# Order of the stripe-1 adjacency loads, the x load and the first channel-mean step at the start of each graph

A Trainium2 kernel in raw Bass, reviewed for correctness before it was run.

## The reference

~~~python
import numpy as np
import jax
import jax.numpy as jnp
def _softmax(x, axis=-1):
    return jax.nn.softmax(x, axis=axis)
def _gelu(x):
    return jax.nn.gelu(x, approximate=True)
def _silu(x):
    return jax.nn.silu(x)
def _sigmoid(x):
    return jax.nn.sigmoid(x)
def _layernorm(x, axis=-1, eps=1e-05):
    m = jnp.mean(x, axis=axis, keepdims=True)
    v = jnp.var(x, axis=axis, keepdims=True)
    return (x - m) / jnp.sqrt(v + eps)
def _scatter_add(tgt, idx, src, axis=0):
    return tgt.at[idx].add(src)
def _segment_sum(src, seg, n):
    return jax.ops.segment_sum(src, seg, n)
kernel_name = 'mk_adj_resnorm_d4_adj_r2_531361'
def setup_inputs(seed: int=0):
    np.random.seed(seed)
    _w = jnp.asarray
    def _rec_inputs():
        import jax
        import jax.numpy as jnp
        _gk = jax.random.key(seed)
        x = -0.000929 + 1 * jax.random.normal(jax.random.fold_in(_gk, 1), (8, 2048, 64), jnp.float32)
        _a = jax.random.bernoulli(jax.random.fold_in(_gk, 2), 0.000976562, (8, 2048, 2048))
        _a = jnp.logical_or(_a, jnp.eye(2048, dtype=bool))
        _af = _a.astype(jnp.float32)
        _af = _af * jax.random.uniform(jax.random.fold_in(_gk, 3), (8, 2048, 2048), jnp.float32, 0.05, 1)
        adj = _af
        _nm = jnp.ones((8, 2048), dtype=bool)
        nodemask = jnp.where(_nm, 1.0, 0.0).astype(jnp.float32)
        return (x, adj, nodemask)
    x, adj, nodemask = _rec_inputs()
    def _L0_gnn_setup():
        import jax, jax.numpy as jnp
        import numpy as np
        B, N, C, R = (4, 2048, 64, 16)
        EPS = 1e-12
        key = jax.random.key(seed)
        k_x, k_w, k_u = jax.random.split(key, 3)
        x = jax.random.normal(k_x, (B, N, C), dtype=jnp.float32)
        W = jax.random.uniform(k_w, (B, N, N), dtype=jnp.float32)
        U = 0.01 * jax.random.normal(k_u, (N, R), dtype=jnp.float32)
        w_scale = jnp.asarray(1.0, dtype=jnp.float32)
        return {'x': x, 'W': W, 'U': U, 'w_scale': w_scale}
    _L0_gnn_all = _L0_gnn_setup()
    _L0_gnn_in = {k: v for k, v in _L0_gnn_all.items() if k in ('U', 'w_scale')}
    del _L0_gnn_all
    def _L1_gnn_setup():
        import jax, jax.numpy as jnp
        import numpy as np
        NORM = 1.0
        def _glorot(key, shape):
            fan_in, fan_out = shape
            lim = float(np.sqrt(6.0 / (fan_in + fan_out)))
            return jax.random.uniform(key, shape, jnp.float32, -lim, lim)
        def _gcn_layer(h, adj, W, b):
            msg = h @ W + b
            agg = jnp.einsum('bij,bjd->bid', adj, msg) / NORM
            return jax.nn.relu(agg)
        key = jax.random.key(seed)
        ks = jax.random.split(key, 12)
        B, N = (8, 1024)
        latent, hidden, out_dim = (64, 128, 64)
        inp = {'latent_features': jax.random.normal(ks[0], (B, N, latent), jnp.float32), 'adjacency_matrix': jax.random.uniform(ks[1], (B, N, N), jnp.float32), 'node_mask': jnp.ones((B, N, 1), jnp.float32), 'W0': _glorot(ks[2], (latent, hidden)), 'b0': jnp.zeros((hidden,), jnp.float32), 'W1': _glorot(ks[3], (hidden, hidden)), 'b1': jnp.zeros((hidden,), jnp.float32), 'W2': _glorot(ks[4], (hidden, hidden)), 'b2': jnp.zeros((hidden,), jnp.float32), 'Wout': _glorot(ks[5], (hidden, out_dim)), 'bout': jnp.zeros((out_dim,), jnp.float32)}
        return inp
    _L1_gnn_all = _L1_gnn_setup()
    _L1_gnn_in = {k: v for k, v in _L1_gnn_all.items() if k in ('W0', 'b0', 'W1', 'b1', 'W2', 'b2', 'Wout', 'bout')}
    del _L1_gnn_all
    def _L2_gnn_setup():
        import jax, jax.numpy as jnp
        import numpy as np
        B, N, F_IN, F_OUT = (128, 256, 64, 64)
        key = jax.random.key(seed)
        k1, k2, k3, k4 = jax.random.split(key, 4)
        stdv = 1.0 / np.sqrt(F_OUT)
        inp = jax.random.normal(k1, (B, N, F_IN), dtype=jnp.float32)
        adj = jax.random.uniform(k2, (B, N, N), dtype=jnp.float32)
        weight = jax.random.uniform(k3, (F_IN, F_OUT), minval=-stdv, maxval=stdv, dtype=jnp.float32)
        bias = jax.random.uniform(k4, (F_OUT,), minval=-stdv, maxval=stdv, dtype=jnp.float32)
        return {'input': inp, 'adj': adj, 'weight': weight, 'bias': bias}
    _L2_gnn_all = _L2_gnn_setup()
    _L2_gnn_in = {k: v for k, v in _L2_gnn_all.items() if k in ('weight', 'bias')}
    del _L2_gnn_all
    def _L3_gnn_setup():
        import jax, jax.numpy as jnp
        import numpy as np
        B, N, D_IN, D_OUT = (16, 1024, 64, 64)
        BN_EPS = 1e-05
        key = jax.random.key(seed)
        k_x, k_adj, k_len, k_w = jax.random.split(key, 4)
        x = jax.random.normal(k_x, (B, N, D_IN), dtype=jnp.float32)
        adj_matrix = jax.random.uniform(k_adj, (B, N, N), dtype=jnp.float32)
        lengths = jax.random.randint(k_len, (B,), N // 2, N + 1)
        mask = (jnp.arange(N)[None, :] < lengths[:, None]).astype(jnp.float32)
        weight = jax.random.normal(k_w, (D_IN, D_OUT), dtype=jnp.float32) * np.sqrt(2.0 / (D_IN + D_OUT))
        bias = jnp.zeros((D_OUT,), dtype=jnp.float32)
        gamma = jnp.ones((D_OUT,), dtype=jnp.float32)
        beta = jnp.zeros((D_OUT,), dtype=jnp.float32)
        return {'x': x, 'adj_matrix': adj_matrix, 'mask': mask, 'weight': weight, 'bias': bias, 'gamma': gamma, 'beta': beta}
    _L3_gnn_all = _L3_gnn_setup()
    _L3_gnn_in = {k: v for k, v in _L3_gnn_all.items() if k in ('weight', 'bias', 'gamma', 'beta')}
    del _L3_gnn_all
    return {'x': x, 'adj': adj, 'nodemask': nodemask, 'L0_gnn_U': _L0_gnn_in['U'], 'L0_gnn_w_scale': _L0_gnn_in['w_scale'], 'L1_gnn_W0': _L1_gnn_in['W0'], 'L1_gnn_b0': _L1_gnn_in['b0'], 'L1_gnn_W1': _L1_gnn_in['W1'], 'L1_gnn_b1': _L1_gnn_in['b1'], 'L1_gnn_W2': _L1_gnn_in['W2'], 'L1_gnn_b2': _L1_gnn_in['b2'], 'L1_gnn_Wout': _L1_gnn_in['Wout'], 'L1_gnn_bout': _L1_gnn_in['bout'], 'L2_gnn_weight': _L2_gnn_in['weight'], 'L2_gnn_bias': _L2_gnn_in['bias'], 'L3_gnn_weight': _L3_gnn_in['weight'], 'L3_gnn_bias': _L3_gnn_in['bias'], 'L3_gnn_gamma': _L3_gnn_in['gamma'], 'L3_gnn_beta': _L3_gnn_in['beta']}
def reference(x, adj, nodemask, L0_gnn_U, L0_gnn_w_scale, L1_gnn_W0, L1_gnn_b0, L1_gnn_W1, L1_gnn_b1, L1_gnn_W2, L1_gnn_b2, L1_gnn_Wout, L1_gnn_bout, L2_gnn_weight, L2_gnn_bias, L3_gnn_weight, L3_gnn_bias, L3_gnn_gamma, L3_gnn_beta):
    import jax
    import jax.numpy as jnp
    def _L0_gnn_ref(x, W, U, w_scale):
        import jax, jax.numpy as jnp
        import numpy as np
        B, N, C, R = (4, 2048, 64, 16)
        EPS = 1e-12
        Ws = 0.5 * (W + jnp.swapaxes(W, -1, -2))
        A = jax.nn.sigmoid(U @ U.T)
        K = Ws * A[None, :, :]
        deg = jnp.maximum(K.sum(axis=-1), EPS)
        d = jax.lax.rsqrt(deg)
        K = K * d[:, :, None] * d[:, None, :]
        return w_scale * jnp.einsum('bnm,bmc->bnc', K, x)
    def _L1_gnn_ref(latent_features, adjacency_matrix, node_mask, W0, b0, W1, b1, W2, b2, Wout, bout):
        import jax, jax.numpy as jnp
        import numpy as np
        NORM = 1.0
        def _glorot(key, shape):
            fan_in, fan_out = shape
            lim = float(np.sqrt(6.0 / (fan_in + fan_out)))
            return jax.random.uniform(key, shape, jnp.float32, -lim, lim)
        def _gcn_layer(h, adj, W, b):
            msg = h @ W + b
            agg = jnp.einsum('bij,bjd->bid', adj, msg) / NORM
            return jax.nn.relu(agg)
        h = _gcn_layer(latent_features, adjacency_matrix, W0, b0)
        h = _gcn_layer(h, adjacency_matrix, W1, b1)
        h = _gcn_layer(h, adjacency_matrix, W2, b2)
        return (h @ Wout + bout) * node_mask
    def _L2_gnn_ref(input, adj, weight, bias):
        import jax, jax.numpy as jnp
        import numpy as np
        B, N, F_IN, F_OUT = (128, 256, 64, 64)
        support = jnp.einsum('bnf,fo->bno', input, weight)
        out = jnp.einsum('bmn,bmo->bno', adj, support)
        return out + bias
    def _L3_gnn_ref(x, adj_matrix, mask, weight, bias, gamma, beta):
        import jax, jax.numpy as jnp
        import numpy as np
        B, N, D_IN, D_OUT = (16, 1024, 64, 64)
        BN_EPS = 1e-05
        y = jnp.matmul(adj_matrix, x) + x
        y = jnp.matmul(y, weight) + bias
        norm = jnp.linalg.norm(y, axis=2, keepdims=True)
        y = y / jnp.maximum(norm, 1e-12)
        m = mask[..., None]
        cnt = jnp.sum(mask)
        mean = jnp.sum(y * m, axis=(0, 1)) / cnt
        var = jnp.sum((y - mean) ** 2 * m, axis=(0, 1)) / cnt
        y = ((y - mean) / jnp.sqrt(var + BN_EPS) * gamma + beta) * m
        return jax.nn.relu(y)
    x = _layernorm(x + _L0_gnn_ref(x, adj, L0_gnn_U, L0_gnn_w_scale), axis=-1)
    x = _layernorm(x + _L1_gnn_ref(x, adj, nodemask[..., None], L1_gnn_W0, L1_gnn_b0, L1_gnn_W1, L1_gnn_b1, L1_gnn_W2, L1_gnn_b2, L1_gnn_Wout, L1_gnn_bout), axis=-1)
    x = _layernorm(x + _L2_gnn_ref(x, adj, L2_gnn_weight, L2_gnn_bias), axis=-1)
    x = _layernorm(x + _L3_gnn_ref(x, adj, nodemask, L3_gnn_weight, L3_gnn_bias, L3_gnn_gamma, L3_gnn_beta), axis=-1)
    return x
_drawn_inputs = setup_inputs
def setup_inputs(seed=0):
    import zlib
    import numpy as np
    out = dict(_drawn_inputs(seed))
    spreads = {'L1_gnn_b0': (0.0, 0.1),
     'L1_gnn_b1': (0.0, 0.1),
     'L1_gnn_b2': (0.0, 0.1),
     'L1_gnn_bout': (0.0, 0.1),
     'L3_gnn_bias': (0.0, 0.711),
     'L3_gnn_gamma': (1.0, 0.2),
     'L3_gnn_beta': (0.0, 0.1)}
    factors = {'L0_gnn_U': 64.0}
    for name, (base, spread) in spreads.items():
        noise = np.random.default_rng([zlib.crc32(name.encode()), seed]).standard_normal(out[name].shape)
        drawn = base * np.exp(spread * noise) if base else spread * noise
        out[name] = jnp.asarray(drawn.astype(out[name].dtype))
    for name, factor in factors.items():
        out[name] = (out[name] * factor).astype(out[name].dtype)
    return out
~~~

## The kernel before

This version passed the check below.

Parts that the change does not touch are left out, as marked.

~~~python
import concourse.bass as bass
from concourse import mybir
from contextlib import ExitStack
F32 = mybir.dt.float32
F16 = mybir.dt.float16
BF16 = mybir.dt.bfloat16
ALU = mybir.AluOpType
ACT = mybir.ActivationFunctionType
AX = mybir.AxisListType
P = 128
B, N, C, H = 8, 2048, 64, 128
T = N // P
TP = T // 2
W = 512
HALF = T // 2
Q = N // W
TQ = W // P
R = 16
NC_ = T * C
LAYERS = 3
LN_EPS = 1e-5
DEG_EPS = 1e-12
BN_EPS = 1e-5
NORM_FLOOR = 1e-12
def build(nc, x_in, adj, mask_in, ut, wscale, w0, w1, w2, wout, l2w, l3w, b0, b1, b2, bout, l2b, l3b,
          gamma, beta, ident_in, fold_in, pick_in, out):
    ctx = ExitStack()
    with ctx:
        def sb(name, shape, dt=F32):
            return ctx.enter_context(nc.sbuf_tensor(name, shape, dt))
        def sem(name):
            return ctx.enter_context(nc.semaphore(name))
        def sems(name, n):
            return [sem(f"{name}{i}") for i in range(n)]
        y_all = nc.dram_tensor("y_all", (B, P, NC_), F32).ap()
        x3_all = nc.dram_tensor("x3_all", (B, P, NC_), F32).ap()
# ... lines 37 to 82 left out
        acc = ctx.enter_context(nc.psum_tensor("acc", [P, Q, W], F32))
        side = ctx.enter_context(nc.psum_tensor("side", [P, 2, 2, W], F32))
# ... lines 85 to 93 left out
        x_in_done = sem("x_in_done")
        turned = sems("turned", Q)
        uu_done = sems("uu_done", Q)
        at_hi = sems("at_hi", Q)
        at_lo = sems("at_lo", Q)
        row_used = sems("row_used", Q)
        gated = sems("gated", Q)
        k_done = sems("k_done", Q)
# ... lines 102 to 123 left out
        y_masked = sem("y_masked")
        y_summed = sem("y_summed")
        y_shift = sem("y_shift")
        y_diff = sem("y_diff")
        y_diff2 = sem("y_diff2")
        y_diff2m = sem("y_diff2m")
        y_stats = sem("y_stats")
        e_sum = sem("e_sum")
        res_step = sem("res_step")
        res_done = sem("res_done")
        cent_sum = sem("cent_sum")
        cent_mean = sem("cent_mean")
        cent_x = sem("cent_x")
        e_sq = sem("e_sq")
        e_var = sem("e_var")
        e_veps = sem("e_veps")
        e_inverse = sem("e_inverse")
        e_newton = sem("e_newton")
        e_rstd = sem("e_rstd")
        e_x = sem("e_x")
        x_hi = sem("x_hi")
        x_lo = sem("x_lo")
        y_bias = sem("y_bias")
        y_sq = sem("y_sq")
        y_var = sem("y_var")
        y_floor = sem("y_floor")
        y_rstd = sem("y_rstd")
        y_done = sem("y_done")
        y_out = sem("y_out")
        x3_out = sem("x3_out")
        fy_in = sems("fy_in", B)
        fx_in = sems("fx_in", B)
        f_dve = sem("f_dve")
        sums_ready = sem("sums_ready")
        sums_mm = sem("sums_mm")
        var_inverse = sem("var_inverse")
        var_root = sem("var_root")
        shift_ready = sem("shift_ready")
        z_scaled = sem("z_scaled")
        z_shifted = sem("z_shifted")
        z_masked = sem("z_masked")
        z_step = sem("z_step")
        z_mean = sem("z_mean")
        z_centred = sem("z_centred")
        z_sq = sem("z_sq")
        z_var = sem("z_var")
        z_inverse = sem("z_inverse")
        z_root = sem("z_root")
        z_newton = sem("z_newton")
        z_out = sem("z_out")
        f_out = sem("f_out")
        csum = part[:, 0, :]
        all_ones = w2s
        EPI = 3
        HC = HALF * C
        def half(ap, h):
            return ap[:, h * HC:(h + 1) * HC]
        def tiles(ap, h):
            return half(ap, h).rearrange("p (t c) -> p t c", c=C)
        def spread(ap, h):
            return ap[:, h * HALF:(h + 1) * HALF].unsqueeze(2).broadcast_to([P, HALF, C])
        def over_tiles(ap, n, w):
            return ap.unsqueeze(1).broadcast_to([P, n, w])
        def at_q(part_, i, q):
            return at[:, part_, bass.ds(i, 1), q * W:(q + 1) * W].rearrange("p a w -> p (a w)")
        def natural(e, h):
            bank = acc[:, h, :] if e == 3 else turn[:, h, :]
            return bank.rearrange("p (t c) -> p t c", c=C)
        def ring_block(s, q):
            return row_ring[:, q, :] if s == 0 else col_ring[:, q, :, :].rearrange("p t c -> p (t c)")
        PRODS = Q - 1 + Q
        N_CONSTS = 6 + 6 + 2 + 5 + 1 + 1
        W0_STEP = 8
        U_STEPS = W0_STEP + 3 * 4 + 3
        MEANS, INVERSE, ROOT, NEWTON = [9 * C + k * 2 * T for k in range(4)]
        OPEN = 1
        OPEN_K = 2
        def start_at_one(eng, *opened):
            for s in opened:
                eng.sem_inc(s, OPEN)
        block = ctx.enter_context(nc.Block())
        @block.sync
        def _(sp):
            def blocks(b, i, col_free, row_free):
                for q in range(Q):
                    for free, count in col_free:
                        sp.wait_ge(free[q], count)
                    sp.dma_start(col_ring[:, q, :, :],
                                 adj[bass.ds(b, 1), q * W:(q + 1) * W, bass.ds(i * P, P)]
                                 .rearrange("a (t p) c -> p (a t) c", p=P)).then_inc(col_in[q], 16)
                    for free, count in row_free:
                        sp.wait_ge(free[q], count)
                    sp.dma_start(row_ring[:, q, :], row_block(b, i, q)).then_inc(row_in[q], 16)
            def row_block(b, i, q):
                return adj[bass.ds(b, 1), bass.ds(i * P, P), q * W:(q + 1) * W].rearrange("a p c -> p (a c)")
            for dst, src in ((ident, ident_in), (fold, fold_in), (w1s, w1), (w2s, w2), (wouts, wout), (mask, mask_in)):
                sp.dma_start(dst[:, :], src).then_inc(consts_in, 16)
            for h in range(2):
                sp.dma_start(w0s[h * C:(h + 1) * C, :], w0).then_inc(consts_in, 16)
                sp.dma_start(l2ws[h * C:(h + 1) * C, :], l2w).then_inc(consts_in, 16)
                sp.dma_start(l3ws[h * C:(h + 1) * C, :], l3w).then_inc(consts_in, 16)
            for n, v in enumerate((b1, b2)):
                sp.dma_start(bias[:, n, :], v.partition_broadcast(P)).then_inc(consts_in, 16)
            for n, v in enumerate((bout, l2b, l3b, gamma, beta)):
                sp.dma_start(cbias[:, n, :], v.partition_broadcast(P)).then_inc(consts_in, 16)
            sp.dma_start(wsc[:, :], wscale.partition_broadcast(P)).then_inc(consts_in, 16)
            sp.dma_start(w0row, w0[C - 1, :].partition_broadcast(P)).then_inc(consts_in, 16)
            with sp.Fori(0, B) as b:
                last = [(row_lo, b * T + OPEN)]
                blocks(b, 0, last, last)
                sp.wait_ge(x3_out, (b + 1) * 16)
                sp.wait_ge(x_lo, b * 6 + OPEN)
                sp.dma_start(x[:, :], x_in[bass.ds(b, 1), :, :].rearrange("a p n -> p (a n)")).then_inc(x_in_done, 16)
                with sp.Fori(1, T) as i:
                    blocks(b, i, [(turned, b * T + i + OPEN)], [(row_used, b * T + i + OPEN)])
                for s in range(2):
                    for q in range(Q):
                        sp.wait_ge((row_used if s == 0 else turned)[q], (b + 1) * T + OPEN)
                        sp.dma_start(ring_block(s, q), row_block(b, s, q)).then_inc((row_in if s == 0 else col_in)[q], 16)
                with sp.Fori(1, TP) as jj:
                    for s in range(2):
                        for q in range(Q):
                            sp.wait_ge(row_lo[q], b * T + jj * 2 + s - 1 + OPEN)
                            sp.dma_start(ring_block(s, q), row_block(b, jj * 2 + s, q))\
                              .then_inc((row_in if s == 0 else col_in)[q], 16)
            yf = at[:, 0, 0:8, :].rearrange("p a n -> p (a n)").bitcast(F32)
            xf = at[:, 0, 8:16, :].rearrange("p a n -> p (a n)").bitcast(F32)
            sp.wait_ge(y_out, 16 * (B + 1))
            sp.wait_ge(x3_out, 16 * (B + 1))
            sp.wait_ge(at_used, B * T + T)
            for b in range(B):
                sp.dma_start(yf[:, b * NC_:(b + 1) * NC_], y_all[b]).then_inc(fy_in[b], 16)
            for b in range(B):
                sp.dma_start(xf[:, b * NC_:(b + 1) * NC_], x3_all[b]).then_inc(fx_in[b], 16)
            for b in range(B):
                sp.wait_ge(z_out, b + 1)
                sp.dma_start(out[b], xf[:, b * NC_:(b + 1) * NC_]).then_inc(f_out, 16)
            sp.wait_ge(f_out, 16 * B)
        @block.tensor
        def _(pe):
            def unit(b, i, q):
                n = b * T + i
                pe.wait_ge(col_in[q], (b * (T + TP) + i + 1) * 16)
                before, more = (q + 2) % Q, int(q >= 2)
                pe.wait_ge(at_lo[before], n + more + OPEN)
                for t in range(TQ):
                    mm = nc.tensor.transpose(turn[:, q % 2, t * P:(t + 1) * P], col_ring[:, q, t, :], ident[:, :])
                mm.then_inc(turned[q], 1)
                pe.wait_ge(gated[before], n + more + OPEN)
                nc.tensor.matmul(uu[:, q % 2, :], ul[:, bass.ds(i * P, P)], ur[:, q * W:(q + 1) * W],
                                 start=True, stop=True).then_inc(uu_done[q], 1)
            def k_product(n, s, q, first=False, last=False):
                pe.wait_ge(v_done, n + 1)
                mm = nc.tensor.matmul(acc[0:C, q, :], v[:, s, :], k_slot[:, s, q * W:(q + 1) * W],
                                      start=first, stop=last)
                mm.then_inc(k_used[q], 1)
            def project(e, weights, c):
                k = C if e == 0 else P
                for t in range(c * TQ, (c + 1) * TQ):
                    mm = nc.tensor.matmul(natural(e, t // HALF)[:, t % HALF, :], ht[0:k, t * P:(t + 1) * P],
                                          weights, start=True, stop=True)
                if c % 2:
                    mm.then_inc(proj, 1)
            def project_all(e, b, weights):
                for c in range(Q):
                    pe.wait_ge(evac, (b * 4 + e) * Q + (Q if e == 3 else c + 1))
                    project(e, weights, c)
            def hidden(b, c):
                pe.wait_ge(evac, (b * 4 + 1) * Q + c + 1)
                nc.tensor.matmul(uu[:, c % 2, :], w0s[:, :], ht[:, c * W:(c + 1) * W], start=True, stop=True)\
                  .then_inc(hid_mm, 1)
            def messages(b, k, c):
                pe.wait_ge(relu, (b * LAYERS + k - 1) * Q + c + 1)
                n = (b * 2 + k - 1) * Q + c
                if k > 1 or c >= 2:
                    pe.wait_ge(msg_f, n - 1)
                for t in range(TQ):
                    a = (c * TQ + t) * P
                    mm = nc.tensor.matmul(turn[:, c % 2, t * H:(t + 1) * H], ht[:, a:a + P], (w1s, w2s)[k - 1][:, :],
                                          start=True, stop=True)
                mm.then_inc(msg_mm, 1)
            def agg_step(b, k, c, j, start=False, stop=False):
                s = k - 1
                hi = pair[:, s, 0, bass.ds(j * P, P)]
                lo = pair[:, s, 1, bass.ds(j * P, P)]
                nc.tensor.matmul(acc[:, c, :], hi, at_q(0, j, c), start=start, stop=False)
                nc.tensor.matmul(acc[:, c, :], hi, at_q(1, j, c), start=False, stop=False)
                return nc.tensor.matmul(acc[:, c, :], lo, at_q(0, j, c), start=False, stop=stop)
            def aggregate(b, k, c):
                agg_step(b, k, c, 0, start=True)
                with pe.Fori(1, T - 1, 2) as j:
                    agg_step(b, k, c, j)
                    agg_step(b, k, c, j + 1)
                agg_step(b, k, c, T - 1, stop=True).then_inc(agg, 1)
            def aggregate_tiles(b, k, c, g):
                for j in range(g * TQ, (g + 1) * TQ):
                    mm = agg_step(b, k, c, j, start=(j == 0), stop=(j == T - 1))
                if g == Q - 1:
                    mm.then_inc(agg, 1)
            def first_aggregates(b, k, between):
                for g in range(2):
                    pe.wait_ge(msg_lo, (b * 2 + k - 1) * Q + g + 1)
                    aggregate_tiles(b, k, 0, g)
                    for step in between[g]:
                        step()
                for g in range(2):
                    aggregate_tiles(b, k, 1, g)
                for g in range(2, Q):
                    pe.wait_ge(msg_lo, (b * 2 + k - 1) * Q + g + 1)
                    for c in range(2):
                        aggregate_tiles(b, k, c, g)
            def x_step(i, c, h, start=False, stop=False):
                xi = xs[:, bass.ds(i, 1), :].rearrange("p a c -> p (a c)")
                return nc.tensor.matmul(acc[:, c, :], xi, at_q(h, i, c), start=start, stop=stop)
            def x_steps(c, lo, hi):
                for k in range(2):
                    x_step(lo, c + k, 0, start=(lo == 0))
                    x_step(lo, c + k, 1)
                with pe.Fori(lo + 1, min(hi, T - 1)) as i:
                    for k in range(2):
                        x_step(i, c + k, 0)
                        x_step(i, c + k, 1)
                if hi == T:
                    for k in range(2):
# ... lines 348 to 364 left out
            def at_products(lo, hi):
                with pe.Fori(lo, hi) as i:
                    at_product(i)
            def layer_3(b, more):
# ... lines 369 to 404 left out
            def layers_0_to_2(b):
                n = b * T
                with pe.Fori(2, TP) as jj:
                    two_stripes(b, jj)
                for q in range(1, Q):
# ... lines 410 to 445 left out
                row_product(b, 1, 1)
                with pe.Fori(1, TP // 2) as jj:
                    row_product(b, jj * 2, 0)
                    row_product(b, jj * 2 + 1, 1)
                pe.wait_ge(x_lo, b * 6 + 4 + OPEN)
                row_product(b, HALF, 0)
                row_product(b, HALF + 1, 1)
                with pe.Fori(TP // 2 + 1, TP - 1) as jj:
                    row_product(b, jj * 2, 0)
                    row_product(b, jj * 2 + 1, 1)
                row_product(b, T - 2, 0)
                row_product(b, T - 1, 1, last=True)
                project_all(2, b, l2ws[:, :])
            start_at_one(pe, *turned, *slot_used)
            for used in k_used:
                pe.sem_inc(used, OPEN_K)
# ... lines 462 to 468 left out
            layers_0_to_2(0)
            with pe.Fori(1, B) as b:
                layer_3(b - 1, True)
                layers_0_to_2(b)
# ... lines 473 to 479 left out
        def _(act):
            def head(b, i, q):
                n = b * T + i
                act.wait_ge(turned[q], n + 1 + OPEN)
                if q == 0:
                    act.wait_ge(at_used, n + 1)
# ... lines 486 to 552 left out
            def layers_0_to_2(b, with_stats=False):
                with act.Fori(2, TP - 1) as jj:
                    pair_of_stripes(b, jj, False)
                pair_of_stripes(b, TP - 1, True)
# ... lines 557 to 595 left out
                for q in range(1, Q):
                    row_high(b, 1, 1, q)
                with act.Fori(2, TP) as jj:
                    for s in range(2):
                        for q in range(Q):
# ... lines 601 to 640 left out
            layers_0_to_2(0)
            with act.Fori(1, B) as b:
                layer_3(b - 1, True)
                layers_0_to_2(b, True)
# ... lines 645 to 663 left out
        def _(dve):
            def unit(b, jj, s, q, first=False):
# ... lines 666 to 672 left out
                k = k_slot[:, s, q * W:(q + 1) * W]
                nc.vector.tensor_tensor(k, row_ring[:, q, :], turn[:, q % 2, :], ALU.add).then_inc(row_used[q], 1)
                nc.vector.tensor_tensor(at_q(1, i, q), turn[:, q % 2, :], at_q(0, i, q), ALU.subtract)\
                  .then_inc(at_lo[q], 1)
                if q % 2:
                    dve.wait_ge(row_used[q], n + 1 + OPEN)
                    dve.wait_ge(gated[q], n + 1 + OPEN)
                    nc.vector.scalar_tensor_tensor(k, k, 1.0, gate[:, 1, :], ALU.mult, ALU.mult,
# ... lines 681 to 690 left out
            def u_next(ins):
                u[0] += 1
                ins.then_inc(u_step, 1)
                dve.wait_ge(u_step, u[0])
            def mean_x(b):
                dve.wait_ge(x_in_done, (b + 1) * 16)
                nc.vector.tensor_reduce(mean[:, :], x[:, :].rearrange("p (t c) -> p t c", c=C), AX.X, ALU.add)\
# ... lines 698 to 785 left out
                dve.wait_ge(msg_f, n + 1)
                dve.wait_ge(msg_hi, n + 1)
                cols = slice(c * W, (c + 1) * W)
                nc.vector.tensor_tensor(pair[:, k - 1, 1, cols], rows[:, c % 2, :], pair[:, k - 1, 0, cols],
                                        ALU.subtract).then_inc(msg_lo, 1)
            def row_low(b, i, s, q):
                dve.wait_ge(row_hi[q], b * T + i + 1)
                cols = slice(q * W, (q + 1) * W)
                nc.vector.tensor_tensor(pair[:, s, 1, cols], ring_block(s, q), pair[:, s, 0, cols], ALU.subtract)\
                  .then_inc(row_lo[q], 1)
            def stripe(b, jj, s, first=False, start=False):
                unit(b, jj, s, 0, first=first)
                if not start:
                    degree(b * T + jj * 2 + s - 1, 1 - s)
                for q in range(1, Q):
                    unit(b, jj, s, q)
            def y_sums(b):
                dve.wait_ge(y_masked, b + 1)
                sums = y_sum[:, bass.ds(b * C, C)]
                nc.vector.tensor_reduce(sums, sq.rearrange("p (t c) -> p c t", c=C), AX.X, ALU.add).then_inc(y_summed, 1)
                dve.wait_ge(y_summed, b + 1)
                nc.vector.scalar_tensor_tensor(y_mean, sums, -1.0, over[:, bass.ds(b, 1)].broadcast_to([P, C]),
                                               ALU.mult, ALU.mult).then_inc(y_shift, 1)
            def y_squares(b):
                sq_tiles = sq.rearrange("p (t c) -> p t c", c=C)
                dve.wait_ge(y_diff2, b + 1)
                nc.vector.tensor_tensor(sq_tiles, sq_tiles, mask[:, bass.ds(b * T, T)].unsqueeze(2).broadcast_to([P, T, C]),
                                        ALU.mult).then_inc(y_diff2m, 1)
                dve.wait_ge(y_diff2m, b + 1)
                nc.vector.tensor_reduce(y_sqs[:, bass.ds(b * C, C)], sq.rearrange("p (t c) -> p c t", c=C), AX.X, ALU.add)\
                  .then_inc(y_stats, 1)
            def finish_weights():
                for w in (wouts[:, :], l2ws[:, :], cbias[:, 0, :], cbias[:, 1, :]):
                    u_next(nc.vector.tensor_reduce(csum[:, 0:1], w, AX.X, ALU.add))
                    u_next(nc.vector.tensor_scalar(csum[:, 1:2], csum[:, 0:1], -1.0 / C, None, ALU.mult))
                    u_next(nc.vector.tensor_scalar(w, w, csum[:, 1:2], None, ALU.add))
                u_next(nc.vector.tensor_reduce(count[:, :], mask[:, :].rearrange("p (b t) -> p b t", t=T), AX.X, ALU.add))
                u_next(nc.vector.tensor_scalar(over[:, :], count[:, :], 1.0, None, ALU.max))
                u_next(nc.vector.reciprocal(over[:, :], over[:, :]))
                assert u[0] == U_STEPS
            def layers_0_to_2(b, with_stats=False):
                with dve.Fori(2, TP) as jj:
                    for s in range(2):
                        stripe(b, jj, s)
                degree((b + 1) * T - 1, 1)
                if type(b) is int and b == 0:
                    finish_weights()
                dve.wait_ge(v_done, (b + 1) * T)
                nc.vector.tensor_scalar(wd[:, :], d[:, :], wsc[:, :], 0.5, ALU.mult, ALU.mult).then_inc(wd_done, 1)
                dve.wait_ge(wd_done, b + 1)
                for h in range(2):
                    ins = nc.vector.tensor_tensor(tiles(x, h), tiles(x, h), spread(mean, h), ALU.add)
                ins.then_inc(cent_x, 1)
                norm(b, 0)
                for c in range(Q):
                    message(b, 1, c)
                if with_stats:
                    y_sums(b - 1)
                for c in range(Q):
                    message(b, 2, c)
                if with_stats:
                    y_squares(b - 1)
                for q in range(Q):
                    row_low(b, 0, 0, q)
                norm(b, 1, rows_between=True)
                with dve.Fori(2, TP) as jj:
                    for s in range(2):
                        for q in range(Q):
                            row_low(b, jj * 2 + s, s, q)
                norm(b, 2)
            def layer_3(b, more):
                if more:
                    for s in range(2):
                        stripe(b + 1, 0, s, first=True, start=(s == 0))
                    mean_x(b + 1)
                for h in range(2):
                    dve.wait_ge(proj, b * 8 + 6 + h + 1)
                    if h == 0:
                        dve.wait_ge(y_out, (b + 1) * 16)
                    nc.vector.tensor_tensor(tiles(y, h), natural(3, h), over_tiles(cbias[:, 2, :], HALF, C),
                                            ALU.add).then_inc(y_bias, 1)
                if more:
                    stripe(b + 1, 1, 0)
                for h in range(2):
                    r = rstd[:, 0, h * HALF:(h + 1) * HALF]
                    dve.wait_ge(y_sq, b * 2 + h + 1)
                    nc.vector.tensor_reduce(r, tiles(tmp, h), AX.X, ALU.add).then_inc(y_var, 1)
                    dve.wait_ge(y_var, b * 2 + h + 1)
                    nc.vector.tensor_scalar(r, r, NORM_FLOOR ** 2, None, ALU.max).then_inc(y_floor, 1)
                if more:
                    stripe(b + 1, 1, 1)
                for h in range(2):
                    dve.wait_ge(y_rstd, b * 2 + h + 1)
                    nc.vector.tensor_tensor(tiles(y, h), tiles(y, h), spread(rstd[:, 1, :], h), ALU.mult)\
                      .then_inc(y_done, 1)
            start_at_one(dve, *row_used, *row_lo, *at_lo, k_done[1], k_done[3], x_lo, y_bias)
            u_next(nc.vector.memset(ones[:, :], 1.0))
            u_next(nc.vector.memset(half_neg[:, :], -0.5))
            dve.wait_ge(u_in, (1 + P // R) * 16)
            h1 = xs[:, :, :].rearrange("p t c -> p (t c)").bitcast(BF16)
            u_next(nc.vector.tensor_copy(h1, ht[:, :]))
            for lr in range(2):
                u_next(nc.vector.scalar_tensor_tensor(k_slot[:, lr, :], h1, pick[:, 2 * lr:2 * lr + 1], ht[:, :],
                                                      ALU.mult, ALU.add))
            for lr, dst in ((0, ul), (1, ur)):
                dve.wait_ge(u_rounded, lr + 1)
                u_next(nc.vector.scalar_tensor_tensor(dst[:, :], rounded[lr], pick[:, 2 * lr + 1:2 * lr + 2],
                                                      k_slot[:, lr, :], ALU.mult, ALU.add))
            dve.wait_ge(consts_in, N_CONSTS * 16)
            u_next(nc.vector.tensor_tensor(w0s[:, :], w0s[:, :], w0row, ALU.subtract))
            mean_x(0)
            for jj in range(2):
                for s in range(2):
                    stripe(0, jj, s, first=(jj == 0), start=(jj + s == 0))
            layers_0_to_2(0)
            with dve.Fori(1, B) as b:
                layer_3(b - 1, True)
                layers_0_to_2(b, True)
            layer_3(B - 1, False)
            nc.vector.memset(all_ones[:, :], 1.0).then_inc(const_made, 1)
            y_sums(B - 1)
            yf = at[:, 0, 0:8, :].rearrange("p a n -> p (a n)").bitcast(F32)
            xf = at[:, 0, 8:16, :].rearrange("p a n -> p (a n)").bitcast(F32)
            sqf = at[:, 1, 0:8, :].rearrange("p a n -> p (a n)").bitcast(F32)
            work = at[:, 1, 8:10, :].rearrange("p a n -> p (a n)").bitcast(F32)
            step = [0]
            def link(ins):
                step[0] += 1
                ins.then_inc(f_dve, 1)
                dve.wait_ge(f_dve, step[0])
            def by_graph(ap):
                return ap.rearrange("p (b c) -> p b c", c=C)
            def over_channels(ap):
                return ap.unsqueeze(2).broadcast_to([P, B, C])
            means, rest, about, other = [work[:, k * B * C:(k + 1) * B * C] for k in range(4)]
            dve.wait_ge(y_summed, B)
            dve.wait_ge(at_used, B * T + T)
            link(nc.vector.tensor_reduce(ht[:, 0:C], y_sum[:, :].rearrange("p (b c) -> p c b", c=C), AX.X, ALU.add))
            nc.vector.tensor_reduce(ht[:, C:C + 1], count[:, :], AX.X, ALU.add).then_inc(sums_ready, 1)
            link(nc.vector.tensor_tensor(by_graph(means), by_graph(y_sum[:, :]), over_channels(over[:, :]), ALU.mult))
            link(nc.vector.tensor_tensor(by_graph(other), by_graph(means), over_channels(count[:, :]), ALU.mult))
            link(nc.vector.tensor_tensor(rest, y_sum[:, :], other, ALU.subtract))
            one_over, mu, var = ht[:, 8 * C:8 * C + 1], ht[:, 6 * C:7 * C], ht[:, 3 * C:4 * C]
            dve.wait_ge(sums_mm, 1)
            link(nc.vector.reciprocal(one_over, acc[:, 0, C:C + 1]))
            link(nc.vector.tensor_scalar(mu, acc[:, 0, 0:C], one_over, None, ALU.mult))
            link(nc.vector.tensor_tensor(by_graph(about), by_graph(means), over_tiles(mu, B, C), ALU.subtract))
            link(nc.vector.tensor_tensor(by_graph(other), by_graph(about), over_channels(count[:, :]), ALU.mult))
            link(nc.vector.scalar_tensor_tensor(other, rest, 2.0, other, ALU.mult, ALU.add))
            link(nc.vector.tensor_tensor(other, other, about, ALU.mult))
            y_squares(B - 1)
            dve.wait_ge(y_stats, B)
            link(nc.vector.tensor_tensor(other, other, y_sqs[:, :], ALU.add))
            nc.vector.tensor_reduce(ht[:, 2 * C:3 * C], other.rearrange("p (b c) -> p c b", c=C), AX.X, ALU.add)\
              .then_inc(sums_ready, 1)
            dve.wait_ge(sums_mm, 2)
            link(nc.vector.tensor_scalar(var, acc[:, 1, 0:C], one_over, BN_EPS, ALU.mult, ALU.add))
            nc.vector.reciprocal(var, var).then_inc(var_inverse, 1)
            root, newton = ht[:, 4 * C:5 * C], ht[:, 5 * C:6 * C]
            dve.wait_ge(var_root, 1)
            link(nc.vector.reciprocal(newton, root))
            link(nc.vector.tensor_tensor(newton, newton, var, ALU.mult))
            link(nc.vector.tensor_tensor(root, root, newton, ALU.add))
            scale, shift = ht[:, 4 * C:5 * C], ht[:, 7 * C:8 * C]
            link(nc.vector.scalar_tensor_tensor(scale, root, 0.5, cbias[:, 3, :], ALU.mult, ALU.mult))
            link(nc.vector.tensor_tensor(shift, mu, scale, ALU.mult))
            nc.vector.tensor_tensor(shift, cbias[:, 4, :], shift, ALU.subtract).then_inc(shift_ready, 1)
            def graph(ap, b):
                return ap[:, b * NC_:(b + 1) * NC_]
            def graph_tiles(ap, b):
                return graph(ap, b).rearrange("p (t c) -> p t c", c=C)
            def z_scale(b):
                dve.wait_ge(fy_in[b], 16)
                nc.vector.tensor_tensor(graph_tiles(yf, b), graph_tiles(yf, b), over_tiles(scale, T, C), ALU.mult)\
                  .then_inc(z_scaled, 1)
            def z_residual(b):
                m = ht[:, MEANS + b % 2 * T:MEANS + (b % 2 + 1) * T]
                dve.wait_ge(fx_in[b], 16)
                dve.wait_ge(z_masked, b + 1)
                nc.vector.scalar_tensor_tensor(graph(xf, b), graph(yf, b), 0.0, graph(xf, b), ALU.max, ALU.add)\
                  .then_inc(z_step, 1)
                dve.wait_ge(z_step, 2 * b + 1)
                nc.vector.tensor_reduce(m, graph_tiles(xf, b), AX.X, ALU.add).then_inc(z_step, 1)
                dve.wait_ge(z_step, 2 * b + 2)
                nc.vector.tensor_scalar(m, m, -1.0 / C, None, ALU.mult).then_inc(z_mean, 1)
            def z_deviation(b):
                r = ht[:, INVERSE + b % 2 * T:INVERSE + (b % 2 + 1) * T]
                dve.wait_ge(z_sq, b + 1)
                nc.vector.tensor_reduce(r, graph_tiles(sqf, b), AX.X, ALU.add).then_inc(z_var, 1)
                dve.wait_ge(z_var, 2 * b + 1)
                nc.vector.tensor_scalar(r, r, 1.0 / C, LN_EPS, ALU.mult, ALU.add).then_inc(z_var, 1)
                dve.wait_ge(z_var, 2 * b + 2)
                nc.vector.reciprocal(r, r).then_inc(z_inverse, 1)
            def z_finish(b):
                w = b % 2 * T
                r, root, newton = [ht[:, k + w:k + w + T] for k in (INVERSE, ROOT, NEWTON)]
                dve.wait_ge(z_root, b + 1)
                nc.vector.reciprocal(newton, root).then_inc(z_newton, 1)
                dve.wait_ge(z_newton, 3 * b + 1)
                nc.vector.tensor_tensor(newton, newton, r, ALU.mult).then_inc(z_newton, 1)
                dve.wait_ge(z_newton, 3 * b + 2)
                nc.vector.tensor_tensor(root, root, newton, ALU.add).then_inc(z_newton, 1)
                dve.wait_ge(z_newton, 3 * b + 3)
                nc.vector.scalar_tensor_tensor(graph_tiles(xf, b), graph_tiles(xf, b), 0.5,
                                               root.unsqueeze(2).broadcast_to([P, T, C]), ALU.mult, ALU.mult)\
                  .then_inc(z_out, 1)
            z_scale(0)
            z_scale(1)
            for b in range(B + 2):
                if b < B:
                    z_residual(b)
                if b + 2 < B:
                    z_scale(b + 2)
                if 1 <= b <= B:
                    z_deviation(b - 1)
                if b >= 2:
                    z_finish(b - 2)
        @block.gpsimd
        def _(pool):
            def k_even(n, s, q):
                pool.wait_ge(row_used[q], n + 1 + OPEN)
                pool.wait_ge(gated[q], n + 1 + OPEN)
                k = k_slot[:, s, q * W:(q + 1) * W]
                nc.gpsimd.tensor_tensor(k, k, gate[:, 0, :], ALU.mult).then_inc(k_done[q], 1)
            start_at_one(pool, k_done[0], k_done[2])
# ... lines 1011 to 1047 left out
            def layers_0_to_2(b, with_stats=False):
                with pool.Fori(2, TP) as jj:
                    for s in range(2):
                        stripe(b, jj, s)
# ... lines 1052 to 1072 left out
            layers_0_to_2(0)
            with pool.Fori(1, B) as b:
                layer_3(b - 1, True)
                layers_0_to_2(b, True)
# ... lines 1077 to 1093 left out
def kernel(x, adj, nodemask, L0_gnn_U, L0_gnn_w_scale, L1_gnn_W0, L1_gnn_b0, L1_gnn_W1, L1_gnn_b1, L1_gnn_W2,
           L1_gnn_b2, L1_gnn_Wout, L1_gnn_bout, L2_gnn_weight, L2_gnn_bias, L3_gnn_weight, L3_gnn_bias,
           L3_gnn_gamma, L3_gnn_beta):
    import numpy as np
    import concourse.bacc as bacc
    from concourse.bass_utils import run_bass_kernel_spmd
    products = [(0, 0), (0, 1), (1, 0), (1, 1), (0, 2), (2, 0), (1, 2), (2, 1)]
# ... lines 1101 to 1122 left out
    args = {n: nc.dram_tensor(n, v.shape, mybir.dt.from_np(v.dtype), kind="ExternalInput").ap()
            for n, v in arrays.items()}
    out = nc.dram_tensor("out", (B, P, NC_), F32, kind="ExternalOutput").ap()
# ... lines 1126 to 1130 left out
~~~

## The change

The change lets the adjacency blocks of stripe 1 go out on the sync queue before the load of the node features `x`. That load has to wait until the previous graph's `x3` is stored and its last norm is done, so stripe 1 no longer queues behind it. On the vector engine the prologue's `mean_x(0)` moves behind the first two stripes. The prologue then has the same order as `layer_3`, and the later arrival of `x` holds nothing up.

~~~diff
--- before.py
+++ after.py
@@ -230,12 +230,13 @@
             sp.dma_start(w0row, w0[C - 1, :].partition_broadcast(P)).then_inc(consts_in, 16)
             with sp.Fori(0, B) as b:
                 last = [(row_lo, b * T + OPEN)]
                 blocks(b, 0, last, last)
+                blocks(b, 1, [(turned, b * T + 1 + OPEN)], [(row_used, b * T + 1 + OPEN)])
                 sp.wait_ge(x3_out, (b + 1) * 16)
                 sp.wait_ge(x_lo, b * 6 + OPEN)
                 sp.dma_start(x[:, :], x_in[bass.ds(b, 1), :, :].rearrange("a p n -> p (a n)")).then_inc(x_in_done, 16)
-                with sp.Fori(1, T) as i:
+                with sp.Fori(2, T) as i:
                     blocks(b, i, [(turned, b * T + i + OPEN)], [(row_used, b * T + i + OPEN)])
                 for s in range(2):
                     for q in range(Q):
                         sp.wait_ge((row_used if s == 0 else turned)[q], (b + 1) * T + OPEN)
@@ -892,12 +893,13 @@
                 u_next(nc.vector.scalar_tensor_tensor(dst[:, :], rounded[lr], pick[:, 2 * lr + 1:2 * lr + 2],
                                                       k_slot[:, lr, :], ALU.mult, ALU.add))
             dve.wait_ge(consts_in, N_CONSTS * 16)
             u_next(nc.vector.tensor_tensor(w0s[:, :], w0s[:, :], w0row, ALU.subtract))
-            mean_x(0)
             for jj in range(2):
                 for s in range(2):
                     stripe(0, jj, s, first=(jj == 0), start=(jj + s == 0))
+                if jj == 0:
+                    mean_x(0)
             layers_0_to_2(0)
             with dve.Fori(1, B) as b:
                 layer_3(b - 1, True)
                 layers_0_to_2(b, True)
~~~

## The check

The check is the build for the chip, then a run in the instruction-level simulator with its race detector on. The run must end, and the outputs must be finite and agree with the reference within bounds. The ways it can end:

A. it passes
B. a data race: two accesses to the same memory (SBUF, PSUM or DRAM) that nothing orders, a PSUM bank conflict among them
C. a semaphore race: a wait that different increments can meet, or an increment or clear that is not ordered with a wait and can change what the wait sees
D. deadlock or hang: instructions wait on each other for ever, whether the build finds the cycle, the simulator stops, or the run times out
E. NaN or inf turns up in an output or on the way
F. wrong values: finite, but they differ from the reference by more than the check allows
G. a read of memory that was never written or still holds another tile's data, or an access out of bounds
H. the build refuses the kernel: no space, an operand or instruction that the hardware rules do not allow, or a check of the builder such as low-precision accumulation
I. the chip stops the program with an error

## The review, before the run

**Wait cycles on the sync queue, graph 0.** SP is in order, so the x load now sits behind the waits of `blocks(b, 1, ...)`. Those need `turned[q] >= 2` and `row_used[q] >= 2` at b = 0, meaning the PE transpose and the DVE add of stripe 0.
- With `mean_x(0)` still first on DVE this would be a cycle: DVE waits for `x_in_done`, SP for `row_used`, which DVE increments.
- The second hunk removes it. `stripe(0, 0, 0)` and `stripe(0, 0, 1)` now precede `mean_x(0)`.
- Stripe 0 uses blocks 0. Stripe 1 uses blocks 1, which need only stripe 0. The x load then needs `x3_out >= 16` and `x_lo >= 1`. DVE opens `x_lo`; the opening of `x3_out` is omitted but unchanged.

**Later graphs.** At b >= 1, `blocks(b, 0, last, last)` already waits for the previous graph's `row_lo`. The new stop needs PE and DVE to finish stripe 0 of graph b inside `layer_3(b - 1, True)`.
- DVE begins that function with `stripe(b + 1, 0, s, ...)` for both s and only then calls `mean_x(b + 1)`, so it needs no new x first.
- The PE `unit` waits on `col_in`, `at_lo` and `gated`, none of which x feeds.
- `x3_out` and `x_lo` come from graph b-1, which never needs the x of graph b.

**Counts.** The peeled call uses `b * T + 1 + OPEN`, exactly what `Fori(1, T)` used at i = 1. The loop now starts at 2. Each graph still has T col and T row loads per q in this phase, so PE's `(b * (T + TP) + i + 1) * 16` stays right. `x_in_done` still gains 16 per graph against `(b + 1) * 16`.

**Ring reuse.** Column block 1 overwrites `col_ring[:, q]` only after `turned[q]` shows stripe 0 transposed. Row block 1 overwrites `row_ring[:, q]` only after `row_used[q]`. Both waits imply that the previous load into that slot landed, so two loads never share a count in flight. Safe.

**x buffer.** Its overwrite keeps both waits, `x3_out` and `x_lo`, and is issued later than before. The Trainium skill's DMA page says queue order does not order completion. `mean_x` waits on `x_in_done` itself.

**u_step chain.** `mean_x` does not use `u_next`. `W0_STEP` stays 8: two memsets, one copy, two products, two sums and the w0 subtraction. The `U_STEPS` assertion is unaffected.

**Products and slot reuse.** `k_product` waits for `v_done`, which plausibly needs the mean. DVE first reuses a k slot in `stripe(0, 1, 0)`, now directly after `mean_x(0)`. Stripe 1 uses the other slot and needs no product of stripe 0. `degree(0, 0)` runs before the mean is known, as it already does in `layer_3`.

**Least trusted place.** The prologues of PE, ACT and Pool are not shown. The old DVE prologue made the mean before any stripe.
- If ACT or Pool waits for `cent_mean` before its share of stripe 0, or ACT before its stripe-1 heads, the new order deadlocks.
- If the maker of `v` leaned on DVE order instead of waiting on `cent_mean`, graph 0 would now race.
- Steady state argues against both. There DVE already runs two stripes, including `degree` of stripe 0, before `mean_x(b + 1)`. A shared stripe routine that uses the mean must therefore already wait explicitly and late enough.
- PE's products likely lag the units.
- Only prologue code written separately for the old order could break this.

**Shapes and numerics.** `blocks(b, 1, ...)` uses the same access patterns with a constant index, as `blocks(b, 0, ...)` does. No arithmetic, dtype or PSUM bank changes.

A 0.80, B 0.04, C 0.01, D 0.12, E 0.005, F 0.01, G 0.01, H 0.004, I 0.001

Forecast: A

## The result

The version passed the check.

## An earlier try

An earlier version of this change deadlocked:

~~~text
DeadlockException: Deadlock detected!
simulate(): machine quiescent with 18 timeline(s) still parked — deadlock:
  core 0 I-3619: parked on SemWait { wait: SyncWait { sync_type: semaphore, id: 117, ant_name: Some("turned2"), wait_mode: sem_ge_imm, wait_value: Some(2), wait_reg: None }, receive_overhead_ns: 8 }
  core 0 I-3621: parked on DeviceAcquire { device: Engine { engine: Activation, component: WAIT_STAGE }, role: OTHER, parts: DeviceParts { mask: 65535, mode: 0 } }
  core 0 I-414: parked on DeviceAcquire { device: Engine { engine: PE, component: WAIT_STAGE }, role: OTHER, parts: DeviceParts { mask: 65535, mode: 0 } }
  core 0 I-414: parked on SemWait { wait: SyncWait { sync_type: semaphore, id: 127, ant_name: Some("at_lo0"), wait_mode: sem_ge_imm, wait_value: Some(2), wait_reg: None }, receive_overhead_ns: 29 }
  core 0 I-415: parked on DeviceAcquire { device: Engine { engine: PE, component: WAIT_STAGE }, role: OTHER, parts: DeviceParts { mask: 65535, mode: 0 } }
  core 0 I-416: parked on DeviceAcquire { device: Engine { engine: PE, component: WAIT_STAGE }, role: OTHER, parts: DeviceParts { mask: 65535, mode: 0 } }
[cut]
~~~

From that version to this one:

~~~diff
--- before.py
+++ after.py
@@ -888,22 +888,23 @@
             for lr in range(2):
                 u_next(nc.vector.scalar_tensor_tensor(k_slot[:, lr, :], h1, pick[:, 2 * lr:2 * lr + 1], ht[:, :],
                                                       ALU.mult, ALU.add))
             for lr, dst in ((0, ul), (1, ur)):
                 dve.wait_ge(u_rounded, lr + 1)
                 u_next(nc.vector.scalar_tensor_tensor(dst[:, :], rounded[lr], pick[:, 2 * lr + 1:2 * lr + 2],
                                                       k_slot[:, lr, :], ALU.mult, ALU.add))
             dve.wait_ge(consts_in, N_CONSTS * 16)
             u_next(nc.vector.tensor_tensor(w0s[:, :], w0s[:, :], w0row, ALU.subtract))
-            mean_x(0)
             for jj in range(2):
                 for s in range(2):
                     stripe(0, jj, s, first=(jj == 0), start=(jj + s == 0))
+                if jj == 0:
+                    mean_x(0)
             layers_0_to_2(0)
             with dve.Fori(1, B) as b:
                 layer_3(b - 1, True)
                 layers_0_to_2(b, True)
             layer_3(B - 1, False)
             nc.vector.memset(all_ones[:, :], 1.0).then_inc(const_made, 1)
             y_sums(B - 1)
             yf = at[:, 0, 0:8, :].rearrange("p a n -> p (a n)").bitcast(F32)
             xf = at[:, 0, 8:16, :].rearrange("p a n -> p (a n)").bitcast(F32)
~~~

## Which parts matter

Each of these was run through the same check:

- the change without its part at lines 234 to 234 (from `sp.wait_ge(x3_out, (b + 1) * 16)`) of the kernel before: deadlocked ("DeadlockException: Deadlock detected! / simulate(): machine quiescent with 5 timeline(s) still parked — deadlock: /   core 0 I-3597: parked on SemWait { wait: SyncWait { sync_type: semaphore, id: 115, ant_name: Some("turned0"), wait_mode: sem_ge_imm, wait_value: Some(3), wait_reg: None }, receive_overhead_ns: 4 }")
- the change without its part at lines 237 to 237 (from `with sp.Fori(1, T) as i:`) of the kernel before: failed with a data race ("RaceCondition: Single-core race (core 0) / WRITE(col_ring) without proper synchronization with prior op READ(col_ring) which is PE instruction #21, but this WRITE is only synchronized with PE instructions through #19. The current op is SDMA packets on HWDGE queue of SP (qSPDynamicHW) engines 0,1,2,3,4,5,6,7,8,9,10,11,12,13,14,15 (#38 on engine 0). / Prior Instruction I-430 :  PE Matmult wait:S[at_lo2]>=2 out=[dt.float32@side_set:[[2048, 128], [1, 128]]] in=[dt.float32@ident_set:[[128, 128], [1, 128]], dt.float32@col_ring_set:[[2048, 128], [1, 128]]] star")
- the change without its part at lines 896 to 896 (from `mean_x(0)`) of the kernel before: deadlocked ("DeadlockException: Deadlock detected! / simulate(): machine quiescent with 18 timeline(s) still parked — deadlock: /   core 0 I-3619: parked on SemWait { wait: SyncWait { sync_type: semaphore, id: 117, ant_name: Some("turned2"), wait_mode: sem_ge_imm, wait_value: Some(2), wait_reg: None }, receive_overhead_ns: 8 }")

## Why

The change moves one stop in an in-order queue, so it holds only if nothing needed to release that stop sits behind the data the queue now delivers later.

**SP and DVE in graph 0.**
- On SP, `blocks(b, 1, ...)` now stands before the x load. At b = 0 it needs `turned[q] >= 2` and `row_used[q] >= 2`, where one count is the opening and one comes from stripe 0.
- `row_used[q]` is raised by the DVE add in `unit`. On DVE, `stripe(0, 0, 0)` now stands before `mean_x(0)`, so DVE raises it without x.
- SP then issues block 1 and the x load, and `dve.wait_ge(x_in_done, (b + 1) * 16)` is met with 16.

**The slip that breaks it.** The earlier try kept `mean_x(0)` first, and it deadlocked. Leaving out that part of the change gives the same message.
- In that version the DVE wait for `x_in_done` stands before every stripe, and the SP x load stands after `blocks(b, 1, ...)`.
- DVE therefore waits for SP's x load. SP, on the row half of block 1 at q = 0, waits for DVE's `row_used[0]`.
- The printed lines show the engines held up by this. PE is parked on `at_lo0 >= 2`. In the code shown, only `unit` with q = 2 waits on `at_lo[0]`, because `before` is (2 + 2) % 4 = 0. The value `n + more + OPEN` is 2 at n = 0, so this is stripe 0, q = 2.
- `at_lo[0]` is raised by the DVE subtract for q = 0, which never ran. `turned[2]` therefore stays at its opening, and the printed wait `turned2 >= 2` cannot be met. ACT's `head` waits for that value at n = 0. The log line names no engine.
- The list is cut, so the DVE and SP waits are read from the code.

**Exactly one load of stripe 1.** `blocks(b, 0, ...)`, `blocks(b, 1, ...)` and `Fori(2, T)` make T = 16 loads per slot. Both slips were run.
- Without the peeled call but with the loop from 2, SP needs `turned[0] >= 0 + 2 + 1 = 3` before its next column load. PE needs `col_in[0] >= 32` for stripe 1, and only 16 has arrived. The run deadlocked with a wait on `turned0 >= 3`; the line names no engine, and ACT's `head` at n = 1 waits for the same value.
- With the peeled call and the loop still from 1, block 1 is loaded twice. The second load waits again for `turned[0] >= 2`, which proves only that stripe 0 was transposed. The run reported a write to `col_ring` racing a PE read that carries `at_lo2 >= 2`. In `unit` as shown, that wait belongs to q = 0 at n = 1, a transpose of stripe 1, so nothing ordered the write after that read.

**Ring slots in the passing version.** Column block 1 goes out after `turned[q]`, which the last transpose of stripe 0 raises. Row block 1 goes out after `row_used[q]`. Each wait value is what the old loop used at i = 1.

**Later graphs.** In `layer_3`, DVE runs `stripe(b + 1, 0, s, ...)` for both s before `mean_x(b + 1)`. The peeled loads are thus released before DVE asks for x. The x load keeps its waits on `x3_out` and `x_lo`. The pass covers all eight graphs.

**Not settled.** The prologues of ACT and Pool and most of PE's are left out, so their tolerance of the later mean rests on the pass. Whether the new order is faster is not shown. Other places for `mean_x(0)`, such as after `stripe(0, 0, 0)` alone, were not run.

## On a chip

The pass leaves open how the loads actually overlap on a chip and whether the reordering gains any time; no chip run is shown. For correctness, the Trainium skill's DMA page says DMAs of one queue are not ordered in completion. The code shown relies on completion semaphores and ring-slot waits, so that point should carry over, apart from the row-load waits in lines left out.

## The review in hindsight

The forecast was right. The deciding step was the first one: "With `mean_x(0)` still first on DVE this would be a cycle: DVE waits for `x_in_done`, SP for `row_used`, which DVE increments." The earlier try and the run without that part both deadlocked. The review also saw that the second hunk removes the cycle.

The count of T loads per slot was the other point that mattered, and two left-out-part runs broke exactly there.

One sentence was looser than it should be: PE's `unit` waits on `at_lo` and `gated`, "none of which x feeds". No x data reaches `at_lo`, but DVE raises it in program order, so a DVE parked on x withholds it. The earlier try shows PE parked on `at_lo0` for that reason. The conclusion for later graphs still held, because the bullet before it had checked that DVE runs both stripes before `mean_x(b + 1)`.

The doubt about the prologues of ACT, Pool and PE could not be closed from the printed lines. Arguing from the steady state was reasonable, and the pass agrees with its conclusion.

## What to carry to other kernels

When a load moves later on an in-order queue, list the waits it now stands behind. For each engine that raises those semaphores, check that it does so before it waits for the moved load, directly or through another engine, in the prologue as well as in the loop. When a loop trip is peeled, change the call and the loop bound together: a missing load starved the counts and deadlocked here. A doubled load reused a wait value that covered only the previous contents of the slot, and it raced.
